# A change to a kernel

A Trainium2 kernel in raw Bass. Each change is traced through the code before it is run; then its result is given, and at the end why.

## The inputs

The reference program's inputs, by name, type and shape:

~~~text
x: float32 [32, 512, 64, 64]
L0_conv_conv1_w: float32 [128, 512]
L0_conv_bn1_g: float32 [128]
L0_conv_bn1_b: float32 [128]
L0_conv_bn1_m: float32 [128]
L0_conv_bn1_v: float32 [128]
L0_conv_q_w: float32 [64, 128]
L0_conv_bnq_g: float32 [64]
L0_conv_bnq_b: float32 [64]
L0_conv_bnq_m: float32 [64]
L0_conv_bnq_v: float32 [64]
L0_conv_k_w: float32 [16, 128]
L0_conv_v_w: float32 [32, 128]
L0_conv_bnv_g: float32 [32]
L0_conv_bnv_b: float32 [32]
L0_conv_bnv_m: float32 [32]
L0_conv_bnv_v: float32 [32]
L0_conv_emb: float32 [16, 15, 15]
L0_conv_bn2_g: float32 [128]
L0_conv_bn2_b: float32 [128]
L0_conv_bn2_m: float32 [128]
L0_conv_bn2_v: float32 [128]
L0_conv_conv3_w: float32 [512, 128]
L0_conv_bn3_g: float32 [512]
L0_conv_bn3_b: float32 [512]
L0_conv_bn3_m: float32 [512]
L0_conv_bn3_v: float32 [512]
~~~

## The kernel

This version passes the check below. Parts that the changes do not touch are left out, as marked.

~~~python
from contextlib import ExitStack
import concourse.bass as bass
from concourse.bass import OrderedEngineSet
from concourse import mybir
F32 = mybir.dt.float32
BF16 = mybir.dt.bfloat16
ALU = mybir.AluOpType
ACT = mybir.ActivationFunctionType
AX_X = mybir.AxisListType.X
P = 128
EPS = 1e-5
GROUPS = 32
R = 15
PAD = (R - 1) // 2
CHUNK = 1024
HALF = 512
NPART = 3
SPLIT = [(0, 0), (0, 1), (0, 2), (1, 0), (1, 1), (2, 0)]
NG = len(SPLIT)
BLK = 8
WROWS = 21
WCOLS = 22
TROWS = 6 * WROWS
UNITS = 6
TILE_OF = [0, 1, 2, 1, 2, 3]
HALF_OF = [0, 0, 0, 1, 1, 1]
VSLOT = [0, 1, 2, 0]
NS = 8
GUARD = 8
BY_DVE = {0: (5, 7), 1: (1, 3, 5), 2: (1, 3), 3: (3,), 4: (3,), 5: (1, 3, 5, 7)}
ACT_SLOTS = [(u, s) for u in range(UNITS) for s in range(NS) if s not in BY_DVE[u]]
DVE_SLOTS = [(u, s) for u in range(UNITS) for s in range(NS) if s in BY_DVE[u]]
STATS_AT = {1: (0, 0, 0, 0, 2, 2, 2, 2), 2: (1, 1, 1, 2, 1, 1, 2, 1), 3: (2, 2, 2, 2, 2, 2, 2, 0)}
VEC_TILES = [0, 2, 3, 6, 9, 12, 15]
POOL_TILES = [n for n in range(16) if n not in VEC_TILES]
NVEC, NPOOL = len(VEC_TILES), len(POOL_TILES)
HEAD = 1
def front_only():
    return ["gm", "gv", "c0", "nb", "c1", "q0", "k0", "c2", "q1", "k1", "c3", "q2", "k2", "q3", "k3", "cl", "cp"]
def lead_names():
    return [f"w0.{s}" for s in range(NS)] + ["r0", "r1"]
def mix_names():
    order = ["c0", "nb", "c1", "q0", "k0", "o0.0", "o0.1", "c2", "q1", "k1", "o0.2", "o0.3", "c3", "q2", "k2", "q3", "k3",
             "o1.0", "o1.1", "o1.2", "o1.3", "cl", "o2.0", "cp", "o2.1", "o2.2", "o2.3"]
    lead = lead_names()
    for t in range(4):
        order += [f"o3.{t}", lead[t]]
    return order + lead[4:]
def lam_names():
    return [f"w{u}.{s}" for u in range(1, UNITS) for s in range(NS)]
def placed(order, first=0):
    out, n = {}, first
    for name in order:
        if name[0] == "w":
            out[name] = int(name[3:]) % 2
        elif name[0] == "r":
            out[name] = int(name[1])
        elif name in ("gm", "gv"):
            out[name] = 1
        elif name.startswith("o3"):
            out[name] = 2 + int(name[3:]) % 2
        elif name == "cp":
            out[name] = out["cl"]
        else:
            out[name] = n % 4
            n += 1
    return out
def lambda_block(nc, x, w1, bn1, wq, bnq, wk, wv, bnv, emb, bn2, w3, bn3, out):
    B, C, H, W = x.shape
    N = H * W
    CT = C // P
    MID = w1.shape[0]
    QC = wq.shape[0]
    DK = wk.shape[0]
    DV = wv.shape[0]
    HEADS = QC // DK
    KV = DV + DK
    NCH = N // CHUNK
    NXB = W // BLK
    NYB = H // BLK
    XM = 10
    WPAD = W + 2 * PAD
    PT = N // P
    CPG = C // GROUPS
    KG = DK * NG
    ROW = NYB * DV
    PIX = BLK * BLK
    assert MID == P and HEADS * DV == P and DV == 32 and NCH == 4 and CT == 4 and HEADS == 4 and PIX == 64
    xv = x.rearrange("b (c p) h w -> b p c (h w)", p=P)
    ov = out.rearrange("b (c p) h w -> b p c (h w)", p=P)
    ctx = ExitStack()
    with ctx:
        def sb(name, shape, dt=F32):
            return ctx.enter_context(nc.sbuf_tensor(name, shape, dt))
        def sem(name):
            return ctx.enter_context(nc.semaphore(name))
        X = sb("X", [P, NCH, CT, CHUNK])
        region = sb("region", [P, 2 * 8192])
        Qt = sb("Qt", [P, HEADS * N], BF16)
        V = sb("V", [P, 3, NXB, ROW])
        S = sb("S", [P, HEADS, HALF])
# ... lines 102 to 110 left out
        E14 = sb("E14", [KG, 36], BF16)
        kS = sb("kS", [P, PT, DK])
        vbias = sb("vbias", [P, DV])
        st = sb("st", [P, CT, 2 * NCH, 6])
# ... lines 115 to 127 left out
        bcur = sb("bcur", [P, CT])
# ... lines 129 to 134 left out
        qD = nc.dram_tensor("q_parts", (QC, NPART, N), BF16, kind="Internal").ap()
        vD = nc.dram_tensor("v_windows", (WPAD, WROWS, ROW), F32, kind="Internal").ap()
        hD = nc.dram_tensor("lambda_sums", (2, NCH, DV, HEADS, HALF), F32, kind="Internal").ap()
        vR = nc.dram_tensor("v_rest", (WPAD, ROW), F32, kind="Internal").ap()
        Q = Qt[0:KG, :].rearrange("p (hc n b) -> p hc n b", hc=HEADS * NCH, n=PIX)
        Qg = Qt[0:KG, :].rearrange("p (h c n b) -> p h c n b", h=HEADS, c=NCH, n=PIX)
        low = Qt[96:96 + WCOLS, :].bitcast(F32)
        Vrem = low[:, 0:NXB * ROW].rearrange("p (xb r) -> p xb r", xb=NXB)
        Wrem = low[:, 2048:4096].rearrange("p (u h b n) -> p u h b n", u=2, h=HEADS, b=64)
        rep = low[0:DK, 4096:4096 + KG]
        clS = low[0:DK, 4096 + KG:4096 + KG + DV]
        Wt = region[:, :].rearrange("p (u h b n) -> p u h b n", u=2, h=HEADS, b=64)
        vS = region[:, 0:PT * DV].rearrange("p (n c) -> p n c", c=DV)
        o1 = 8192
        h1 = region[:, o1:o1 + 2048].rearrange("p (u n) -> p u n", u=2)
        T = [S[:, 0:2, :].rearrange("p h n -> p (h n)"), S[:, 2:4, :].rearrange("p h n -> p (h n)"), h1[:, 0, :], h1[:, 1, :]]
        q0 = region[0:QC, o1 + 2048:o1 + 4096].bitcast(BF16)
        q12 = region[QC:2 * QC, o1 + 2048:o1 + 6144].bitcast(BF16).rearrange("p (a n) -> p a n", a=2)
        vX = region[0:W, o1 + 4096:o1 + 4096 + BLK * XM * DV].rearrange("p (r m v) -> p r m v", r=BLK, m=XM)
        r1 = region[QC:2 * QC, o1 + 6144:o1 + 8192].rearrange("p (u n) -> p u n", u=2)
        o = 0
        w1r = region[:, o:o + C]; o += C
# ... lines 157 to 160 left out
        ident = region[:, o:o + P]; o += P
        rep0 = region[0:DK, o:o + KG].rearrange("k (a g) -> k a g", g=NG); o += KG
        six = region[0:DK, o:o + 2 * NG].rearrange("k (i g) -> k i g", g=NG); o += 2 * NG
        RR = R * R
        emb6 = region[0:KG, o:o + RR]; o += RR
# ... lines 166 to 168 left out
        ring = [ctx.enter_context(nc.psum_tensor(f"ring{i}", [P, CHUNK], F32)) for i in range(4)]
        def bank_of(k):
            return ring[2 + k // 2][:, (k % 2) * HALF:(k % 2 + 1) * HALF]
        setup_in = sem("setup_in")
        setup_mask = sem("setup_mask")
# ... lines 174 to 224 left out
        half_sum = sem("half_sum")
        half_relu = sem("half_relu")
        pool_out = sem("pool_out")
        dve_link = sem("dve_link")
        x_in = [sem(f"x_in{j}") for j in range(NCH)]
        res_in = [sem(f"res_in{j}") for j in range(NCH)]
        out_done = [sem(f"out_done{j}") for j in range(NCH)]
        q_out = [sem(f"q_out{j}") for j in range(NCH)]
        q_in = [sem(f"q_in{j}") for j in range(NCH)]
        v_out = sem("v_out")
        v_in = [sem(f"v_in{t}") for t in range(4)]
# ... lines 236 to 238 left out
        PRO = front_only() + lead_names()
        LAM = lam_names()[:-4] + ["gm"] + lam_names()[-4:-2] + ["gv"] + lam_names()[-2:]
        LAM_END = lam_names()
        MIX = mix_names()
        END = [f"o{n // 4}.{n % 4}" for n in range(16)]
        AT_PRO = placed(PRO)
        AT_MIX = placed(MIX)
        AT_LAM = placed(LAM)
        AT_LAM_END = placed(LAM_END)
        AT_END = {name: n % 4 for n, name in enumerate(END)}
        def moved(name, im):
            if name[0] == "w":
                at = (int(name[1]), int(name[3:]))
                if at in ACT_SLOTS:
                    return [(w_by_act, im * len(ACT_SLOTS) + ACT_SLOTS.index(at) + 1)]
                return [(w_by_dve, im * len(DVE_SLOTS) + DVE_SLOTS.index(at) + 1)]
            if name == "acc2":
                return [(sum_by_act, im * 4 + 3), (sum_by_dve, im * 4 + 3)]
            if name == "acc3":
                return [(sum_by_act, im * 4 + 4), (sum_by_dve, im * 4 + 4)]
            if name[0] == "o":
                n = int(name[1]) * CT + int(name[3:])
                if n in POOL_TILES:
                    return [(half_sum, im * NPOOL + HEAD + POOL_TILES.index(n) + 1)]
                return [(out_ready, im * NVEC + HEAD + VEC_TILES.index(n) + 1)]
            if name in ("gm", "gv", "nb", "r0", "r1", "cl", "cp"):
                s = {"gm": gmean_ready, "gv": gvar_ready, "nb": nb1_ready, "r0": rem_by_act, "r1": rem_by_dve,
                     "cl": cl_ready, "cp": clp_ready}[name]
                return [(s, im + 1)]
            return [({"c": h1_ready, "q": r1_ready, "k": vs_ready}[name[0]], im * NCH + int(name[1]) + 1)]
        def prior(order, at, before):
            holds, out = dict(before), {}
            for name in order:
                out[name] = holds.get(at[name])
                holds[at[name]] = name
            return out
        LAST_LEAD = {0: "r0", 1: "r1"}
        BEFORE_PRO = prior(PRO, AT_PRO, {})
        BEFORE_LAM = prior(LAM, AT_LAM, LAST_LEAD)
        BEFORE_LAM_END = prior(LAM_END, AT_LAM_END, LAST_LEAD)
        BEFORE_MIX = prior(MIX, AT_MIX, {0: "w5.6", 1: "w5.7", 2: "acc2", 3: "acc3"})
        BEFORE_END = prior(END, AT_END, {0: "w5.6", 1: "w5.7", 2: "acc2", 3: "acc3"})
        def image_of(name, b):
            if name[0] in "oa" or (name[0] == "w" and name[1] != "0"):
                return b
            return b + 1
        def image_lam(name, b):
            return b + 1 if name in ("gm", "gv") else b
        block = ctx.enter_context(nc.Block())
        @block.sync
        def _(sp):
            def load_x(im, j):
                sp.dma_start(X[:, j, :, :], xv[im, :, :, j * CHUNK:(j + 1) * CHUNK]).then_inc(x_in[j], 16)
            def reload(b, j):
                sp.dma_start(X[:, j, :, :], xv[b, :, :, j * CHUNK:(j + 1) * CHUNK]).then_inc(res_in[j], 16)
            def store_q(im, j):
                sp.wait_ge(qparts_ready, im * NCH + j + 1)
                cols = slice(j * CHUNK, (j + 1) * CHUNK)
                sp.dma_start(qD[:, 0, cols], q0[:, cols]).then_inc(q_out[j], 16)
                sp.dma_start(qD[:, 1:NPART, cols], q12[:, :, cols]).then_inc(q_out[j], 16)
            def load_q(im, j):
                sp.wait_ge(q_out[j], im * 32 + 32)
                for g, (a, _e) in enumerate(SPLIT):
                    dst = bass.AP(Qt, g * (HEADS * N) + j * CHUNK, [[NG * HEADS * N, DK], [N, HEADS], [1, CHUNK]])
                    sp.dma_start(dst, qD[:, a, j * CHUNK:(j + 1) * CHUNK].rearrange("(h k) n -> k h n", k=DK))\
                        .then_inc(q_in[j], 16)
            def store_v(im):
                sp.wait_ge(vpad_ready, im * 3 + 3)
                sp.wait_ge(vx_ready, im * (3 * NCH) + 3 * NCH)
                for a, n in ((0, 8), (8, 8), (16, 5)):
                    sp.dma_start(vD[PAD:PAD + W, a:a + n, :],
                                 vX[:, 0:n, a // BLK:a // BLK + NYB, :].rearrange("x r m v -> x r (m v)"))\
                        .then_inc(v_out, 16)
                sp.dma_start(vR[PAD:PAD + W, :], vX[:, 5, 2:2 + NYB, :].rearrange("x m v -> x (m v)"))\
                    .then_inc(v_out, 16)
            def load_v(im):
                sp.wait_ge(v_out, im * 64 + 64)
                for t in range(3):
                    src = bass.AP(vD.tensor, t * TROWS * ROW, [[ROW, P], [BLK * WROWS * ROW, NXB], [1, ROW]])
                    sp.dma_start(V[:, t, :, :], src).then_inc(v_in[t], 16)
                sp.dma_start(Vrem, bass.AP(vR.tensor, 0, [[ROW, WCOLS], [BLK * ROW, NXB], [1, ROW]])).then_inc(vrem_in, 16)
            def load_v3(b):
                sp.wait_ge(first_done, b + 1)
                for p0, n, col in ((0, 84, 18), (84, 42, 4)):
                    src = bass.AP(vD.tensor, col * WROWS * ROW, [[ROW, n], [BLK * WROWS * ROW, NXB], [1, ROW]])
                    sp.dma_start(V[p0:p0 + n, 0, :, :], src).then_inc(v_in[3], 16)
            def shuffle(b, i):
                sp.wait_ge(sum_by_act, b * 4 + 2 * i + 2)
                sp.wait_ge(sum_by_dve, b * 4 + 2 * i + 2)
                sp.dma_start(hD[i].rearrange("c v h n -> (c v) (h n)"), S[:, :, :].rearrange("p h n -> p (h n)"))\
                    .then_inc(h_out[i], 16)
                sp.wait_ge(h_out[i], b * 16 + 16)
                for h in range(HEADS):
                    sp.dma_start(h2[h * DV:(h + 1) * DV, :, i, :], hD[i, :, :, h, :].rearrange("c v n -> v c n"))\
                        .then_inc(h_in[i], 16)
            def store_out(b, n):
                j, t = divmod(n, CT)
                if n in POOL_TILES:
                    sp.wait_ge(pool_out, b * NPOOL + HEAD + POOL_TILES.index(n) + 1)
                else:
                    sp.wait_ge(out_ready, b * NVEC + HEAD + VEC_TILES.index(n) + 1)
                sp.dma_start(ov[b, :, t, j * CHUNK:(j + 1) * CHUNK], X[:, j, t, :]).then_inc(out_done[j], 16)
            for j in range(NCH):
                sp.sem_inc(out_done[j], HEAD)
# ... lines 343 to 348 left out
            emb_at = o - 2 * 128 - 2 * RR
            for g in range(NG):
                dst = bass.AP(region, g * 16384 + emb_at, [[NG * 16384, DK], [1, RR]])
                sp.dma_start(dst, emb.rearrange("k a b -> k (a b)")).then_inc(setup_in, 16)
            sp.wait_ge(setup_pool, 1)
            for n, (bn, size) in enumerate([(bn1, MID), (bn2, P), (bnq, QC), (bnv, DV)]):
                for a in range(4):
                    sp.dma_start(par[0:size, a, n:n + 1],
# ... lines 357 to 367 left out
                    n = min(BLK, WROWS - a)
                    sp.dma_start(vD[x0:x0 + PAD, a:a + n, :],
                                 vX[0:PAD, 0:n, 0:NYB, :].rearrange("x r m v -> x r (m v)")).then_inc(setup_vd, 16)
                sp.dma_start(vR[x0:x0 + PAD, :], vX[0:PAD, 0, 0:NYB, :].rearrange("x m v -> x (m v)"))\
                    .then_inc(setup_vd, 16)
            sp.wait_ge(setup_vd, 8 * 16)
            for j in range(NCH):
                store_q(0, j)
                load_q(0, j)
            store_v(0)
            load_v(0)
            def lam(b, last):
                if not last:
                    for j in range(NCH):
                        sp.wait_ge(out_done[j], b * (16 * CT) + HEAD)
                        load_x(b + 1, j)
                load_v3(b)
                shuffle(b, 0)
                shuffle(b, 1)
            with nc.Fori(0, B - 1, engines=OrderedEngineSet([sp.engine]), hint_back_edge=True,
                         head_slot={sp.engine: 0}) as b:
                lam(b, False)
                store_q(b + 1, 0)
                load_q(b + 1, 0)
                store_out(b, 0)
                store_out(b, 1)
                store_q(b + 1, 1)
                load_q(b + 1, 1)
                store_out(b, 2)
                store_q(b + 1, 2)
                store_out(b, 3)
                store_q(b + 1, 3)
                load_q(b + 1, 2)
                load_q(b + 1, 3)
                store_v(b + 1)
                for n in range(4, 8):
                    store_out(b, n)
                load_v(b + 1)
                for n in range(8, 16):
                    store_out(b, n)
            e = B - 1
            for j in range(NCH):
                sp.wait_ge(out_done[j], e * (16 * CT) + HEAD)
                reload(e, j)
            lam(e, True)
            for n in range(16):
                store_out(e, n)
            for j in range(NCH):
                sp.wait_ge(out_done[j], B * 16 * CT + HEAD)
        N_SETUP_IN = 16 * (5 + NG + 16 + 4 * CT)
        @block.tensor
        def _(pe):
            def take(at, before, name, image, b):
                last = before[name]
                if last is not None:
                    for s, value in moved(last, image(last, b)):
                        pe.wait_ge(s, value)
                return ring[at[name]]
            def taps(u, xo, yo):
                v = int(yo == BLK - 1)
                if TILE_OF[u] == 3:
                    return E3[:, v, xo - 4, GUARD - yo:GUARD - yo + TROWS]
                e0 = GUARD + (6 * TILE_OF[u] - xo + 3) * WROWS - yo
                return Ep[:, v, e0:e0 + TROWS]
            def weights(dst, u, s):
                for i in range(4):
                    pix = 4 * s + i
                    xo, yo = 4 * HALF_OF[u] + pix // BLK, pix % BLK
                    last = nc.tensor.matmul(dst[0:TROWS, i * 256:(i + 1) * 256], taps(u, xo, yo),
                                            Q[:, :, xo * BLK + yo, :], start=(i % 2 == 0), stop=True,
                                            skip_group_check=True)
                last.then_inc(w_full, 1)
            def weights_rest(dst, half):
                for i in range(4):
                    xo = 4 * half + i
                    last = nc.tensor.matmul(dst[96:96 + WCOLS, i * 256:(i + 1) * 256], E14[:, 7 - xo:7 - xo + WCOLS],
                                            Q[:, :, xo * BLK + BLK - 1, :], start=(i % 2 == 0), stop=True,
                                            skip_group_check=True)
                last.then_inc(rem_full, 1)
            def front(name, dst, im):
                kind, j = name[0], int(name[1])
                if kind == "c":
                    for hh in range(2):
                        for c in range(CT):
                            last = nc.tensor.matmul(dst[:, hh * HALF:(hh + 1) * HALF], w1e[:, c, :],
                                                    X[:, j, c, hh * HALF:(hh + 1) * HALF],
                                                    start=(c == 0), stop=(c == CT - 1))
                    last.then_inc(c_full, 1)
                elif kind == "q":
                    pe.wait_ge(h1_ready, im * NCH + j + 1)
                    for hh in range(2):
                        last = nc.tensor.matmul(dst[0:QC, hh * HALF:(hh + 1) * HALF], wqT[:, :],
                                                h1[:, j % 2, hh * HALF:(hh + 1) * HALF], start=True, stop=True)
                    last.then_inc(q_full, 1)
                else:
                    for i in range(CHUNK // P):
                        last = nc.tensor.matmul(dst[:, i * KV:(i + 1) * KV], h1[:, j % 2, i * P:(i + 1) * P],
                                                wkvT[:, :], start=True, stop=True)
                    last.then_inc(k_full, 1)
            def small(name, dst, im):
# ... lines 468 to 471 left out
                elif name == "nb":
# ... lines 473 to 475 left out
                    last.then_inc(nb_full, 1)
                elif name == "cl":
                    for i in range(PT):
                        last = nc.tensor.matmul(dst[96:96 + DK, 0:DV], kS[:, i, :], vS[:, i, :],
                                                start=(i == 0), stop=(i == PT - 1))
                    last.then_inc(cl_full, 1)
# ... lines 482 to 484 left out
            def wait_for(name, im):
# ... lines 486 to 489 left out
                elif name == "c0":
                    pe.wait_ge(w1e_ready, im + 1)
                    for i in range(NCH):
                        pe.wait_ge(x_in[i], im * 16 + 16)
                elif name == "cl":
                    pe.wait_ge(soft_ready, im * NCH + NCH)
                elif name == "cp":
                    pe.wait_ge(cl_ready, im + 1)
                elif name == "w0.0":
                    for j in range(NCH):
                        pe.wait_ge(q_in[j], im * (16 * NG) + 16 * NG)
            def conv3(name, dst):
                j, t = int(name[1]), int(name[3:])
                for yb in range(2):
                    src = h2[:, j, :, yb * 256:(yb + 1) * 256].rearrange("p u (s n) -> p s u n", n=4)
                    last = nc.tensor.matmul(dst[:, yb * HALF:(yb + 1) * HALF], w3T[:, t, :], src, start=True, stop=True)
                last.then_inc(o_full, 1)
            def step(at, before, name, image, b):
# ... lines 508 to 514 left out
                elif name[0] == "w":
                    weights(dst, int(name[1]), int(name[3:]))
                elif name in ("r0", "r1"):
                    weights_rest(dst, int(name[1]))
                elif name in ("gm", "gv", "nb", "cl", "cp"):
                    small(name, dst, im)
                else:
                    front(name, dst, im)
            def content(half):
                for k in range(4):
                    for c in range(NCH):
                        nc.tensor.matmul(bank_of(k)[c * DV:(c + 1) * DV, :]
                                         .rearrange("p (b h n) -> p h n b", b=4, h=HEADS), CLp[:, :],
                                         Qg[:, :, c, half * 32:half * 32 + 32, 4 * k:4 * k + 4],
                                         start=True, stop=False, skip_group_check=True)
            def rest(half, i):
                for g in range(4 * i, 4 * i + 4):
                    for c in range(NCH):
                        dst = bank_of(g // 4)[c * DV:(c + 1) * DV, (g % 4) * P:(g % 4 + 1) * P]
                        yb, xb = 2 * c + g // 8, g % 8
                        nc.tensor.matmul(dst.rearrange("p (h x y) -> p h x y", h=HEADS, x=4)[:, :, :, BLK - 1],
                                         Vrem[:, xb, yb * DV:(yb + 1) * DV], Wrem[:, half, :, c * 16 + g, :],
                                         start=False, stop=False, skip_group_check=True)
            def lam(b, with_next):
                before = BEFORE_LAM if with_next else BEFORE_LAM_END
                for u in range(UNITS):
                    t = TILE_OF[u]
                    for i in range(4):
                        if u < UNITS - 1:
                            for s in (2 * i, 2 * i + 1):
                                name = f"w{u + 1}.{s}"
                                weights(take(AT_LAM, before, name, image_lam, b), u + 1, s)
                        if i == 0:
                            if u == 0:
                                pe.wait_ge(half_sum, b * NPOOL + HEAD)
                                pe.wait_ge(out_ready, b * NVEC + HEAD)
                                pe.wait_ge(clp_ready, b + 1)
                            if u == 3:
                                pe.wait_ge(sum_by_act, b * 4 + 2)
                                pe.wait_ge(sum_by_dve, b * 4 + 2)
                            if u in (0, 3):
                                content(HALF_OF[u])
                            if u == 1:
                                pe.wait_ge(vrem_in, b * 16 + 16)
                                pe.wait_ge(rem_by_act, b + 1)
                                pe.wait_ge(rem_by_dve, b + 1)
                            if u < 3:
                                pe.wait_ge(v_in[t], b * 16 + 16)
                            elif t == 3:
                                pe.wait_ge(v_in[3], b * 32 + 32)
                            pe.wait_ge(w_by_act, b * len(ACT_SLOTS) + sum(a[0] <= u for a in ACT_SLOTS))
                            pe.wait_ge(w_by_dve, b * len(DVE_SLOTS) + sum(a[0] <= u for a in DVE_SLOTS))
                        for g in range(4 * i, 4 * i + 4):
                            for c in range(NCH):
                                yb, xb = 2 * c + g // 8, g % 8
                                last = nc.tensor.matmul(bank_of(i)[c * DV:(c + 1) * DV, (g % 4) * P:(g % 4 + 1) * P],
                                                        V[0:TROWS, VSLOT[t], xb, yb * DV:(yb + 1) * DV],
                                                        Wt[0:TROWS, u % 2, :, c * 16 + g, :],
                                                        start=False, stop=(u % 3 == 2), skip_group_check=True)
                        if u % 3 == 1:
                            rest(HALF_OF[u], i)
                        if u % 3 == 2:
                            last.then_inc(sum_full, 1)
                        elif u == 0 and i == 3:
                            last.then_inc(first_done, 1)
                        if with_next and (u, i) == (UNITS - 2, 1):
                            step(AT_LAM, before, "gm", image_lam, b)
                        if with_next and (u, i) == (UNITS - 2, 2):
                            step(AT_LAM, before, "gv", image_lam, b)
# ... lines 584 to 594 left out
            def at_image(name, b):
                return b
            for name in PRO:
                step(AT_PRO, BEFORE_PRO, name, at_image, 0)
# ... lines 599 to 610 left out
        def move_weights(engine_copy, at, u, s):
            src = ring[at][0:TROWS, :].rearrange("p (n hb) -> p hb n", n=4)
            dst = Wt[0:TROWS, u % 2, :, :, 4 * s:4 * s + 4].rearrange("p h b n -> p (h b) n")
            return engine_copy(dst, src)
        def move_rest(engine_copy, at, half):
            src = ring[at][96:96 + WCOLS, :].rearrange("p (n hb) -> p hb n", n=4)
            return engine_copy(Wrem[:, half, :, :, :].rearrange("p h b n -> p (h b) n"), src)
        def move_sums(engine_copy, k):
            src = bank_of(k).rearrange("p (g h x y) -> p g h y x", g=4, h=HEADS, x=4)
            dst = S[:, :, (k // 2) * 256:(k // 2 + 1) * 256].rearrange("p h (y b x) -> p b h y x", y=BLK, x=4)
            return engine_copy(dst[:, 4 * (k % 2):4 * (k % 2) + 4, :, :, :], src)
        @block.scalar
        def _(act):
            def bn2_relu(b, j):
                if j == 0:
                    for i in range(2):
                        act.wait_ge(h_in[i], b * 64 + 64)
                part = h2[:, j, :, :].rearrange("p u n -> p (u n)")
                nc.scalar.activation(part, part, ACT.Relu, bias=pbi[:, 1:2], scale=psc[:, 1:2]).then_inc(h2_ready, 1)
            def softmax_exp(im, j):
                cols = slice(j * (CHUNK // P), (j + 1) * (CHUNK // P))
                act.wait_ge(kmax_done, im * NCH + j + 1)
                nc.scalar.activation(kS[:, cols, :], kS[:, cols, :], ACT.Exp).then_inc(kexp_done, 1)
            def spread_v(im, j):
                act.wait_ge(vs_ready, im * NCH + j + 1)
                a = 2 * j
                even = vS[0:W, :, :].rearrange("p (a i) v -> p i a v", i=4)
                odd = vS[W:2 * W, :, :].rearrange("p (a i) v -> p i a v", i=4)
                nc.scalar.copy(vX[:, 0:8:2, a + 1:a + 3, :], odd[:, :, a:a + 2, :]).then_inc(vx_ready, 1)
                nc.scalar.copy(vX[:, 1:7:2, a + 1:a + 3, :], even[:, 1:4, a:a + 2, :]).then_inc(vx_ready, 1)
                nc.scalar.copy(vX[:, 7, a:a + 2, :], even[:, 0, a:a + 2, :]).then_inc(vx_ready, 1)
            def relu_half(b, n):
                i = POOL_TILES.index(n)
                act.wait_ge(half_sum, b * NPOOL + HEAD + i + 1)
                nc.scalar.activation(T[i % 4], T[i % 4], ACT.Relu,
                                     bias=bcur[:, n % CT:n % CT + 1]).then_inc(half_relu, 1)
            def slot(at, im, u, s):
                act.wait_ge(w_full, im * (UNITS * NS) + u * NS + s + 1)
                move_weights(nc.scalar.copy, at, u, s).then_inc(w_by_act, 1)
            def sums(b, half, k):
                act.wait_ge(sum_full, b * 8 + half * 4 + k + 1)
                if k == 0:
                    if half == 0:
                        act.wait_ge(pool_out, b * NPOOL + HEAD)
                    else:
                        act.wait_ge(h_out[0], b * 16 + 16)
                move_sums(nc.scalar.copy, k).then_inc(sum_by_act, 1)
            def lam(b, with_next):
                act.wait_ge(v_out, b * 64 + 64)
                act.wait_ge(pool_out, b * NPOOL + HEAD)
                if with_next:
                    nc.scalar.activation(early[:, :], gvar[:, :], ACT.Sqrt)
                for u in range(UNITS):
                    if u < UNITS - 1:
                        for s in range(NS):
                            if (u + 1, s) in ACT_SLOTS:
                                slot(AT_LAM[f"w{u + 1}.{s}"], b, u + 1, s)
                            if u == 2 and s == 4:
                                sums(b, 0, 0)
                            if u == 2 and s == 7:
                                sums(b, 0, 2)
                            if with_next and (u, s) == (UNITS - 2, 6):
                                sqrt_of_var(b + 1)
                    else:
                        sums(b, 1, 0)
                        sums(b, 1, 2)
            def front(name, at, im, with_reload):
                kind, j = name[0], int(name[1])
                src = ring[at[name]]
                if kind == "c":
                    if j == 0:
                        act.wait_ge(nb1_ready, im + 1)
                    if j >= 2:
                        act.wait_ge(k_full, im * NCH + j - 1)
                    act.wait_ge(c_full, im * NCH + j + 1)
                    nc.scalar.activation(h1[:, j % 2, :], src[:, :], ACT.Relu, bias=nb1[:, 0:1]).then_inc(h1_ready, 1)
                    if with_reload:
                        act.dma_start(X[:, j, :, :], xv[im - 1, :, :, j * CHUNK:(j + 1) * CHUNK]).then_inc(res_in[j], 16)
                elif kind == "q":
                    act.wait_ge(q_full, im * NCH + j + 1)
                    for yb in range(2):
                        psum = src[0:QC, yb * HALF:(yb + 1) * HALF].rearrange("p (y b x) -> p x y b", y=BLK, x=BLK)
                        dst = q0[:, j * CHUNK:(j + 1) * CHUNK].rearrange("p (x y u b) -> p u x y b", x=BLK, y=BLK, u=2)
                        last = nc.scalar.activation(dst[:, yb, :, :, :], psum, ACT.Identity, bias=pbi[0:QC, 2:3])
                    last.then_inc(qh_ready, 1)
                else:
                    act.wait_ge(r1_ready, im * NCH + j + 1)
                    nc.scalar.copy(q12[:, 0, j * CHUNK:(j + 1) * CHUNK], r1[:, j % 2, :]).then_inc(qm_done, 1)
                    spread_v(im, j)
                    softmax_exp(im, j)
            def lead(name, at, im):
                if name[0] == "r":
                    if name == "r0":
                        act.wait_ge(rem_full, im * 2 + 1)
                        move_rest(nc.scalar.copy, at[name], 0).then_inc(rem_by_act, 1)
                elif (0, int(name[3:])) in ACT_SLOTS:
                    slot(at[name], im, 0, int(name[3:]))
            def keys_out(at, im):
                act.wait_ge(cl_full, im + 1)
                nc.scalar.copy(clS, ring[at["cl"]][96:96 + DK, 0:DV]).then_inc(cl_ready, 1)
            def sqrt_of_var(im):
                act.wait_ge(gvar_ready, im + 1)
                nc.scalar.activation(rstd[:, :], gvar[:, :], ACT.Sqrt).then_inc(sqrt_done, 1)
            act.wait_ge(setup_dve, 1)
            nc.scalar.activation(psc[:, :], par[:, 3, :], ACT.Sqrt).then_inc(setup_act, 1)
            sqrt_of_var(0)
            act.wait_ge(setup_vd, 8 * 16)
            for name in PRO:
                if name[0] in "wr":
                    lead(name, AT_PRO, 0)
                elif name == "cl":
                    keys_out(AT_PRO, 0)
                elif name[0] in "cqk" and name[1] in "0123":
                    front(name, AT_PRO, 0, False)
            with nc.Fori(0, B - 1, engines=OrderedEngineSet([act.engine]), hint_back_edge=True,
                         head_slot={act.engine: 0}) as b:
                lam(b, True)
                late = []
                for name in MIX:
                    if name[0] in "wr":
                        lead(name, AT_MIX, b + 1)
                    elif name == "cl":
                        keys_out(AT_MIX, b + 1)
                    elif name[0] in "cqk" and name[1] in "0123":
                        front(name, AT_MIX, b + 1, True)
                    for n in late:
                        relu_half(b, n)
                    late = []
                    if name == "c0":
                        bn2_relu(b, 0)
                        bn2_relu(b, 1)
                    if name == "k0":
                        bn2_relu(b, 2)
                        bn2_relu(b, 3)
                    if name[0] == "o" and int(name[1]) * CT + int(name[3:]) in POOL_TILES:
                        late.append(int(name[1]) * CT + int(name[3:]))
                assert not late
            lam(B - 1, False)
            for j in range(NCH):
                bn2_relu(B - 1, j)
            for n in POOL_TILES:
                relu_half(B - 1, n)
        @block.vector
        def _(dve):
            class Chain:
                def __init__(self, base):
                    self.base, self.n = base, 0
                def __call__(self, ins):
                    self.n += 1
                    ins.then_inc(dve_link, 1)
                    dve.wait_ge(dve_link, self.base + self.n)
            def newton(chain, v, r, t):
                for _ in range(2):
                    chain(nc.vector.tensor_tensor(t, r, r, ALU.mult))
                    chain(nc.vector.tensor_tensor(t, t, v, ALU.mult))
                    chain(nc.vector.tensor_scalar(t, t, -0.5, 1.5, ALU.mult, ALU.add))
                    chain(nc.vector.tensor_tensor(r, r, t, ALU.mult))
            def stats_part(im, n):
                j, hh, c = n // 8, n // 4 % 2, n % 4
                if n % 8 == 0:
                    dve.wait_ge(x_in[j], im * 16 + 16)
                return nc.vector.bn_stats(st[:, c, 2 * j + hh, :], X[:, j, c, hh * HALF:(hh + 1) * HALF])
            def gn_aggregate(chain, last, im):
                chain(last)
                nc.vector.memset(gtmp[:, :], 0.0)
                for c in range(CT):
                    done = nc.vector.bn_aggr(mv[:, c, :], st[:, c, :, :].rearrange("p a s -> p (a s)"))
                done.then_inc(stats_ready, 1)
            def gn_mean(chain, at, im):
                dve.wait_ge(gm_full, im + 1)
                nc.vector.tensor_copy(gmean[:, :], ring[at["gm"]][:, 0:CT]).then_inc(gmean_ready, 1)
                dve.wait_ge(gmean_ready, im + 1)
                chain(nc.vector.tensor_tensor(gtmp[:, :], mv[:, :, 0], gmean[:, :], ALU.subtract))
                chain(nc.vector.tensor_tensor(gtmp[:, :], gtmp[:, :], gtmp[:, :], ALU.mult))
                nc.vector.tensor_tensor(gve[:, :], gtmp[:, :], mv[:, :, 1], ALU.add).then_inc(gve_ready, 1)
            def gn_var(at, im):
                dve.wait_ge(gv_full, im + 1)
                nc.vector.tensor_scalar(gvar[:, :], ring[at["gv"]][:, 0:CT], EPS, None, ALU.add).then_inc(gvar_ready, 1)
# ... lines 789 to 797 left out
            def gn_bias(at, im):
                dve.wait_ge(nb_full, im + 1)
                nc.vector.tensor_tensor(nb1[:, :], pbi[:, 0:1], ring[at["nb"]][:, 0:1], ALU.subtract).then_inc(nb1_ready, 1)
            def keep_for_output(chain):
                chain(nc.vector.tensor_copy(rcur[:, :], rstd[:, :]))
                chain(nc.vector.tensor_scalar(r1cur[:, :], rstd[:, :], 1.0, None, ALU.add))
                chain(nc.vector.tensor_copy(bcur[:, :], bnew[:, :]))
            def slot(at, im, u, s):
                dve.wait_ge(w_full, im * (UNITS * NS) + u * NS + s + 1)
                move_weights(nc.vector.tensor_copy, at, u, s).then_inc(w_by_dve, 1)
            def sums(b, half, k):
                dve.wait_ge(sum_full, b * 8 + half * 4 + k + 1)
                if k == 1:
                    if half == 0:
                        dve.wait_ge(pool_out, b * NPOOL + HEAD)
                    else:
                        dve.wait_ge(h_out[0], b * 16 + 16)
                move_sums(nc.vector.tensor_copy, k).then_inc(sum_by_dve, 1)
            def lam(chain, b, with_next):
                n = 0
                dve.wait_ge(v_out, b * 64 + 64)
                dve.wait_ge(pool_out, b * NPOOL + HEAD)
                for u in range(UNITS):
                    if u < UNITS - 1:
                        for s in range(NS):
                            if (u + 1, s) in DVE_SLOTS:
                                slot(AT_LAM[f"w{u + 1}.{s}"], b, u + 1, s)
                            if with_next and (u, s) == (UNITS - 2, 3):
                                gn_mean(chain, AT_LAM, b + 1)
                            if with_next and (u, s) == (UNITS - 2, 5):
                                gn_var(AT_LAM, b + 1)
                            if u == 2 and s == 6:
                                sums(b, 0, 1)
                            if u == 3 and s == 0:
                                sums(b, 0, 3)
                            if with_next and u in STATS_AT:
                                for _ in range(STATS_AT[u][s]):
                                    last = stats_part(b + 1, n)
                                    n += 1
                                    if n == 8 * NCH:
                                        gn_aggregate(chain, last, b + 1)
                    else:
                        if with_next:
                            assert n == 8 * NCH
                            gn_rstd(chain, b + 1)
                        sums(b, 1, 1)
                        sums(b, 1, 3)
            def k_chunk(j):
                n = CHUNK // P
                k, m = kS[:, j * n:(j + 1) * n, :], kst[:, j * n:(j + 1) * n]
                return k, m, m.unsqueeze(2).to_broadcast([P, n, DK])
            def softmax_sum(chain, im, j):
                k, m, spread = k_chunk(j)
                dve.wait_ge(kexp_done, im * NCH + j + 1)
                chain(nc.vector.reduce_sum(m, k, AX_X))
                chain(nc.vector.reciprocal(m, m))
                nc.vector.tensor_tensor(k, k, spread, ALU.mult).then_inc(soft_ready, 1)
            def front(chain, name, at, im):
                kind, j = name[0], int(name[1])
                src = ring[at[name]]
                if kind == "q":
                    if j:
                        softmax_sum(chain, im, j - 1)
                    dve.wait_ge(q_full, im * NCH + j + 1)
                    dve.wait_ge(qh_ready, im * NCH + j + 1)
                    if j >= 2:
                        dve.wait_ge(qparts_ready, im * NCH + j - 1)
                    for yb in range(2):
                        psum = src[0:QC, yb * HALF:(yb + 1) * HALF].rearrange("p (y b x) -> p x y b", y=BLK, x=BLK)
                        hi = q0[:, j * CHUNK:(j + 1) * CHUNK].rearrange("p (x y u b) -> p u x y b", x=BLK, y=BLK, u=2)
                        low = r1[:, j % 2, :].rearrange("p (x y u b) -> p u x y b", x=BLK, y=BLK, u=2)
                        last = nc.vector.scalar_tensor_tensor(low[:, yb, :, :, :], psum, pbi[0:QC, 2:3],
                                                              hi[:, yb, :, :, :], ALU.add, ALU.subtract)
                    last.then_inc(r1_ready, 1)
                elif kind == "k":
                    dve.wait_ge(k_full, im * NCH + j + 1)
                    n = CHUNK // P
                    kv = src[:, 0:n * KV].rearrange("p (n c) -> p n c", c=KV)
                    chain(nc.vector.tensor_copy(kS[:, j * n:(j + 1) * n, :], kv[:, :, DV:KV]))
                    nc.vector.tensor_tensor(vS[:, j * n:(j + 1) * n, :], kv[:, :, 0:DV],
                                            vbias[:, :].unsqueeze(1).to_broadcast([P, n, DV]),
                                            ALU.add).then_inc(vs_ready, 1)
                    k, m, spread = k_chunk(j)
                    chain(nc.vector.reduce_max(m, k, AX_X))
                    nc.vector.tensor_tensor(k, k, spread, ALU.subtract).then_inc(kmax_done, 1)
# ... lines 883 to 891 left out
            def output(chain, name, at, b):
# ... lines 893 to 898 left out
                if n in POOL_TILES:
                    i = POOL_TILES.index(n)
                    if i >= 4:
                        dve.wait_ge(pool_out, b * NPOOL + HEAD + i - 3)
                    elif i < 2:
                        dve.wait_ge(h_out[1], b * 16 + 16)
                    nc.vector.scalar_tensor_tensor(T[i % 4], X[:, j, t, :], rcur[:, t:t + 1],
                                                   src[:, :], ALU.mult, ALU.add).then_inc(half_sum, 1)
                else:
# ... lines 908 to 911 left out
                    nc.vector.scalar_tensor_tensor(X[:, j, t, :], src[:, :], bcur[:, t:t + 1], X[:, j, t, :],
                                                   ALU.add, ALU.max).then_inc(out_ready, 1)
            def lead(name, at, im):
                if name == "w0.0":
                    dve.wait_ge(vx_ready, im * (3 * NCH) + 3 * NCH)
                if name[0] == "r":
                    if name == "r1":
                        dve.wait_ge(rem_full, im * 2 + 2)
                        move_rest(nc.vector.tensor_copy, at[name], 1).then_inc(rem_by_dve, 1)
                elif (0, int(name[3:])) in DVE_SLOTS:
                    slot(at[name], im, 0, int(name[3:]))
            def mixed(chain, order, at, b, im):
                for name in order:
                    if name[0] in "wr":
                        lead(name, at, im)
                    elif name[0] == "o":
                        output(chain, name, at, b)
                    elif name == "nb":
                        gn_bias(at, im)
                    elif name == "cp":
                        content(chain, name, at, im)
                    elif name[0] in "qk":
                        front(chain, name, at, im)
                        if name == "k3":
                            softmax_sum(chain, im, NCH - 1)
# ... lines 937 to 966 left out
            by_dx = Esel.rearrange("p (a b) -> p b a", a=R)
            for i, rows in ((0, R), (1, R - 1)):
                dst = Ep[:, i, GUARD + 3 * WROWS:GUARD + (3 + R) * WROWS].rearrange("p (b a) -> p b a", a=WROWS)
                chain(nc.vector.tensor_copy(dst[:, :, 0:rows], by_dx[:, :, 0:rows]))
            nc.vector.tensor_copy(E14[:, 7:7 + R], Esel[:, (R - 1) * R:R * R])
            for i in range(2):
                for xo in range(4, 8):
                    for n, col, length in ((0, 18, 84), (84, 4, 42)):
                        e0 = GUARD + (col - xo + 3) * WROWS
                        last = nc.vector.tensor_copy(E3[:, i, xo - 4, GUARD + n:GUARD + n + length],
                                                     Ep[:, i, e0:e0 + length])
            chain(last)
            dve.wait_ge(setup_pe, 1)
            nc.vector.tensor_copy(w1T[:, :, :].rearrange("p c n -> p (c n)"), ring[0][:, 0:HALF])
            nc.vector.tensor_copy(w3T[:, :, :].rearrange("p c n -> p (c n)"), ring[0][:, HALF:2 * HALF])
            nc.vector.tensor_copy(wqT[:, :], ring[1][:, 0:QC])
            nc.vector.tensor_copy(wkvT[:, :], ring[1][:, QC:QC + KV])
            chain(nc.vector.tensor_copy(vbias[:, :], ring[1][:, P:P + DV]))
            for n in range(8 * NCH):
                last = stats_part(0, n)
            gn_aggregate(chain, last, 0)
            gn_mean(chain, AT_PRO, 0)
            gn_var(AT_PRO, 0)
            gn_rstd(chain, 0)
            mixed(chain, PRO, AT_PRO, 0, 0)
            keep_for_output(chain)
            pre = chain.n
            LOOP_LINKS = 37
            with nc.Fori(0, B - 1, engines=OrderedEngineSet([dve.engine]), hint_back_edge=True,
                         head_slot={dve.engine: 0}) as b:
                chain = Chain(b * LOOP_LINKS + pre)
                lam(chain, b, True)
                mixed(chain, MIX, AT_MIX, b, b + 1)
                keep_for_output(chain)
                assert chain.n == LOOP_LINKS, chain.n
            chain = Chain((B - 1) * LOOP_LINKS + pre)
            lam(chain, B - 1, False)
            mixed(chain, END, AT_END, B - 1, B)
        @block.gpsimd
        def _(pool):
            nc.gpsimd.memset(par[:, :, :], 1.0).then_inc(setup_pool, 1)
            nc.gpsimd.memset(ident, 0.0).then_inc(setup_pool, 1)
            pool.wait_ge(setup_pool, 2)
            nc.gpsimd.affine_select(out=ident, in_=ident, compare_op=ALU.not_equal, fill=1.0, base=0,
                                    pattern=[[-1, P]], channel_multiplier=1).then_inc(setup_pool, 1)
            nc.gpsimd.memset(six, 0.0).then_inc(setup_gp, 1)
            n = 1
            for i in range(2):
                for gg in range(NG):
                    if SPLIT[gg][1] > i:
                        pool.wait_ge(setup_gp, n)
                        nc.gpsimd.memset(six[:, i, gg:gg + 1], -1.0).then_inc(setup_gp, 1)
                        n += 1
            pool.wait_ge(setup_gp, n)
            nc.gpsimd.memset(rep0, 0.0).then_inc(setup_pool, 1)
            pool.wait_ge(setup_pool, 4)
            nc.gpsimd.affine_select(out=rep0, in_=rep0, compare_op=ALU.not_equal, fill=1.0, base=0,
                                    pattern=[[-1, DK], [0, NG]], channel_multiplier=1).then_inc(setup_gp, 1)
            nc.gpsimd.memset(grp[:, :], 1.0 / CPG).then_inc(setup_gp, 1)
            n += 2
            gv = grp[:, :].rearrange("p (a c) -> p a c", c=CPG)
            pool.wait_ge(setup_gp, n)
            nc.gpsimd.affine_select(out=gv, in_=gv, compare_op=ALU.is_ge, fill=0.0, base=0,
                                    pattern=[[-CPG, P // CPG], [0, CPG]], channel_multiplier=1).then_inc(setup_gp, 1)
            n += 1
            pool.wait_ge(setup_gp, n)
            nc.gpsimd.affine_select(out=gv, in_=gv, compare_op=ALU.is_ge, fill=0.0, base=CPG - 1,
                                    pattern=[[CPG, P // CPG], [0, CPG]], channel_multiplier=-1).then_inc(setup_pool, 1)
            def pad_v(im, after, value):
                pool.wait_ge(after, value)
                pool.wait_ge(pool_out, im * NPOOL + HEAD)
                pool.sem_inc(vpad_turn, 1)
                nc.gpsimd.memset(vX[:, 0:7, 0, :], 0.0).then_inc(vpad_ready, 1)
                nc.gpsimd.memset(vX[:, 7, 8, :], 0.0).then_inc(vpad_ready, 1)
                nc.gpsimd.memset(vX[:, 0:6, 9, :], 0.0).then_inc(vpad_ready, 1)
            def split_q(im, j):
                cols = slice(j * CHUNK, (j + 1) * CHUNK)
                pool.wait_ge(qm_done, im * NCH + j + 1)
                nc.gpsimd.tensor_tensor(q12[:, 1, cols], r1[:, j % 2, :], q12[:, 0, cols], ALU.subtract)\
                    .then_inc(qparts_ready, 1)
            def add_x(b, n):
                j, t = divmod(n, CT)
                i = POOL_TILES.index(n)
                pool.wait_ge(half_relu, b * NPOOL + i + 1)
                nc.gpsimd.tensor_tensor(X[:, j, t, :], X[:, j, t, :], T[i % 4], ALU.add).then_inc(pool_out, 1)
            def mixed(b):
                last, outs = "v", 0
                for name in MIX:
                    if name[0] == "k":
                        if last == "v":
                            pool.wait_ge(vpad_ready, b * 3 + 6)
                        elif last == "o":
                            pool.wait_ge(pool_out, b * NPOOL + HEAD + outs)
                        split_q(b + 1, int(name[1]))
                        last = "k"
                    elif name[0] == "o" and int(name[1]) * CT + int(name[3:]) in POOL_TILES:
                        if last == "k":
                            pool.wait_ge(qparts_ready, (b + 1) * NCH + splits)
                        elif last == "v":
                            pool.wait_ge(vpad_ready, b * 3 + 6)
                        add_x(b, int(name[1]) * CT + int(name[3:]))
                        last, outs = "o", outs + 1
                    if name[0] == "k":
                        splits = int(name[1]) + 1
# ... lines 1071 to 1082 left out
_IN = ["x"] + ["L0_conv_" + n for n in (
    "conv1_w bn1_g bn1_b bn1_m bn1_v q_w bnq_g bnq_b bnq_m bnq_v k_w v_w bnv_g bnv_b bnv_m bnv_v emb "
    "bn2_g bn2_b bn2_m bn2_v conv3_w bn3_g bn3_b bn3_m bn3_v").split()]
def kernel(**inputs):
# ... lines 1087 to 1091 left out
    for name in _IN:
        a = np.ascontiguousarray(inputs[name])
        arrays[name + "_dram"] = a
        ap[name.replace("L0_conv_", "")] = nc.dram_tensor(name + "_dram", a.shape, mybir.dt.from_np(a.dtype),
                                                          kind="ExternalInput").ap()
    out = nc.dram_tensor("out_dram", inputs["x"].shape, F32, kind="ExternalOutput").ap()
# ... lines 1098 to 1100 left out
    got = run_bass_kernel_spmd(nc, [arrays], core_ids=[0])
    return got.results[0]["out_dram"]
~~~

## The check

Each version is built for the chip and then run in the instruction-level simulator with its race detector on. The run must end, and the outputs must be finite and agree with the reference within bounds. A version can fail by a data race, a semaphore race, a deadlock, NaN or inf, wrong values, a read of memory that it has not written, or a refusal by the build. The simulator fills memory that was never written with NaN and refuses most reads of bytes that still belong to an earlier tile.

## Change 1, to the kernel above

~~~diff
--- before.py
+++ after.py
@@ -27,7 +27,7 @@
 VSLOT = [0, 1, 2, 0]
 NS = 8
 GUARD = 8
-BY_DVE = {0: (5, 7), 1: (1, 3, 5), 2: (1, 3), 3: (3,), 4: (3,), 5: (1, 3, 5, 7)}
+BY_DVE = {0: (3, 5), 1: (1, 3, 5), 2: (1, 3), 3: (3,), 4: (3,), 5: (1, 3, 5, 7)}
 ACT_SLOTS = [(u, s) for u in range(UNITS) for s in range(NS) if s not in BY_DVE[u]]
 DVE_SLOTS = [(u, s) for u in range(UNITS) for s in range(NS) if s in BY_DVE[u]]
 STATS_AT = {1: (0, 0, 0, 0, 2, 2, 2, 2), 2: (1, 1, 1, 2, 1, 1, 2, 1), 3: (2, 2, 2, 2, 2, 2, 2, 0)}
@@ -38,14 +38,14 @@
 def front_only():
     return ["gm", "gv", "c0", "nb", "c1", "q0", "k0", "c2", "q1", "k1", "c3", "q2", "k2", "q3", "k3", "cl", "cp"]
 def lead_names():
-    return [f"w0.{s}" for s in range(NS)] + ["r0", "r1"]
+    return ["w0.0", "w0.1", "w0.2", "w0.3", "r0", "r1", "w0.4", "w0.5", "w0.6", "w0.7"]
 def mix_names():
     order = ["c0", "nb", "c1", "q0", "k0", "o0.0", "o0.1", "c2", "q1", "k1", "o0.2", "o0.3", "c3", "q2", "k2", "q3", "k3",
-             "o1.0", "o1.1", "o1.2", "o1.3", "cl", "o2.0", "cp", "o2.1", "o2.2", "o2.3"]
-    lead = lead_names()
+             "o1.0", "o1.1", "o1.2", "o1.3", "cl", "o2.0", "cp", "o2.1", "o2.2", "w0.0", "o2.3", "w0.1"]
+    lead = lead_names()[2:]
     for t in range(4):
-        order += [f"o3.{t}", lead[t]]
-    return order + lead[4:]
+        order += [f"o3.{t}", lead[2 * t], lead[2 * t + 1]]
+    return order
 def lam_names():
     return [f"w{u}.{s}" for u in range(1, UNITS) for s in range(NS)]
 def placed(order, first=0):
@@ -57,7 +57,7 @@
             out[name] = int(name[1])
         elif name in ("gm", "gv"):
             out[name] = 1
-        elif name.startswith("o3"):
+        elif name.startswith("o3") or name in ("o2.2", "o2.3"):
             out[name] = 2 + int(name[3:]) % 2
         elif name == "cp":
             out[name] = out["cl"]
@@ -272,7 +272,7 @@
                 out[name] = holds.get(at[name])
                 holds[at[name]] = name
             return out
-        LAST_LEAD = {0: "r0", 1: "r1"}
+        LAST_LEAD = {0: "w0.6", 1: "w0.7"}
         BEFORE_PRO = prior(PRO, AT_PRO, {})
         BEFORE_LAM = prior(LAM, AT_LAM, LAST_LEAD)
         BEFORE_LAM_END = prior(LAM_END, AT_LAM_END, LAST_LEAD)
@@ -398,12 +398,11 @@
                 store_out(b, 3)
                 store_q(b + 1, 3)
                 load_q(b + 1, 2)
-                load_q(b + 1, 3)
                 store_v(b + 1)
-                for n in range(4, 8):
+                for n in range(4, 7):
                     store_out(b, n)
                 load_v(b + 1)
-                for n in range(8, 16):
+                for n in range(7, 16):
                     store_out(b, n)
             e = B - 1
             for j in range(NCH):
@@ -705,6 +704,12 @@
                         move_rest(nc.scalar.copy, at[name], 0).then_inc(rem_by_act, 1)
                 elif (0, int(name[3:])) in ACT_SLOTS:
                     slot(at[name], im, 0, int(name[3:]))
+            def load_q(im, j):
+                act.wait_ge(q_out[j], im * 32 + 32)
+                for g, (a, _e) in enumerate(SPLIT):
+                    dst = bass.AP(Qt, g * (HEADS * N) + j * CHUNK, [[NG * HEADS * N, DK], [N, HEADS], [1, CHUNK]])
+                    act.dma_start(dst, qD[:, a, j * CHUNK:(j + 1) * CHUNK].rearrange("(h k) n -> k h n", k=DK))\
+                        .then_inc(q_in[j], 16)
             def keys_out(at, im):
                 act.wait_ge(cl_full, im + 1)
                 nc.scalar.copy(clS, ring[at["cl"]][96:96 + DK, 0:DV]).then_inc(cl_ready, 1)
@@ -731,6 +736,7 @@
                         lead(name, AT_MIX, b + 1)
                     elif name == "cl":
                         keys_out(AT_MIX, b + 1)
+                        load_q(b + 1, NCH - 1)
                     elif name[0] in "cqk" and name[1] in "0123":
                         front(name, AT_MIX, b + 1, True)
                     for n in late:
~~~

### Trace

1. The diff, hunk by hunk.
- `BY_DVE[0]` goes from `(5, 7)` to `(3, 5)`. This alters `ACT_SLOTS`, `DVE_SLOTS` and the counts of `w_by_act` and `w_by_dve`.
- `lead_names` puts `r0`, `r1` between `w0.3` and `w0.4`.
- `mix_names` puts `w0.0` after `o2.2`, `w0.1` after `o2.3`, and two lead names after each `o3.t`.
- `placed` sends `o2.2` to ring 2 and `o2.3` to ring 3.
- `LAST_LEAD` becomes `w0.6`, `w0.7`.
- On sync, `load_q(b + 1, 3)` leaves the loop, and `load_v` moves ahead of `store_out(b, 7)`.
- On scalar, a new `load_q` writes Qt, waits on `q_out[3]`, increments `q_in[3]`, and is called after `keys_out`.

2. Slot counts. Unit 0 on ACT is now 0,1,2,4,6,7 and on DVE 3,5. ACT meets them in the order w0.0, w0.1, w0.2, r0, w0.4, w0.6, w0.7, so `ACT_SLOTS.index` grows with program order. DVE meets w0.3, r1, w0.5, likewise ascending. `w_full` counts `u * NS + s + 1`, and PE issues s = 0..7 in order. `rem_full` counts r0 then r1. Per-unit totals stay 6 and 2, so PE's `sum(a[0] <= u ...)` still fits.

3. Ring placement in MIX, by hand. c0 0, nb 1, c1 2, q0 3, k0 0, o0.0 1, o0.1 2, c2 3, q1 0, k1 1, o0.2 2, o0.3 3, c3 0, q2 1, k2 2, q3 3, k3 0, o1.0 1, o1.1 2, o1.2 3, o1.3 0, cl 1, o2.0 2, cp 1, o2.1 3, o2.2 2, w0.0 0, o2.3 3, w0.1 1, o3.0 2, w0.2 0, w0.3 1, o3.1 3, r0 0, r1 1, o3.2 2, w0.4 0, w0.5 1, o3.3 3, w0.6 0, w0.7 1. Does each reuse wait for the former reader? `prior` computes it from the same table:
- w0.0 follows o1.3 (tile 7, `half_sum`).
- w0.1 follows cp (`clp_ready`).
- o2.2 follows o2.0, and o2.3 follows o2.1.
- o3.0 follows o2.2.
- r0 follows w0.2, and r1 follows w0.3.
- w0.4 follows r0: `rem_by_act` at image b+1 gives b + 2, and ACT increments once per image, so image b+1 brings it to b + 2.

The rings end with w0.6 and w0.7, exactly the new `LAST_LEAD`. `image_lam` gives b there, which is the image whose w0 was made before `lam(b)`. Had `LAST_LEAD` stayed at r0 and r1, w1.0 would overwrite w0.6 too early.

4. Prologue. PRO is the front followed by the new leads. k3 is on ring 0, cl and cp on ring 1, so w0.0 waits `vs_ready` and w0.1 waits `clp_ready`. The last holders are again w0.6 and w0.7. The prologue keeps `load_q(0, 3)` on sync, which supplies image 0.

5. Does the early w0.0 overwrite live bytes? `Wt` half 0 is region columns 0..8191, and `vS` is columns 0..1023 of it. Readers of `vS` are cl on PE and `spread_v` on ACT. PE issues cl before w0.0, and the Trainium skill's TensorE page says matmuls start and complete in program order, so `w_full` implies that cl has finished. ACT's own reads are ordered before its w0 copies by a chain of waits: ACT raises `kexp_done` after `spread_v`, DVE awaits it before it raises `soft_ready`, PE awaits that before cl, and ACT's w0 copies wait for `w_full`. DVE's first write is w0.3, and DVE passes `lead("w0.0")` earlier, where it waits `vx_ready` for all 12 copies. DVE wrote `vS` before `vs_ready`, which ACT awaited in `spread_v`. h1, q0, q12, vX and r1 lie from column 8192 on, outside unit 0. The DVE `content` for cp is left out, so its operands are not judged, but w0.1 waits for `clp_ready`. For the old weights, PE's reads of half 0 in u = 4 precede w0.0 on PE.

6. Accumulation bits with r0, r1 in the middle. `weights_rest` writes 96..117; its i = 0 and i = 2 starts clear quadrant 3 of each bank, and i = 1, 3 find clear columns. Then w0.4 writes 126 partitions with `start` on i = 0, 2, which clears four quadrants. No leftover sum is added.

7. The new DMA on ACT. Who writes qD before it? `act.wait_ge(q_out[j], im * 32 + 32)` needs both 16-increments of sync's `store_q(b + 1, 3)`, so the full counts arrived. Destination Qt partitions are 0..95 (g + 6k, k < 16; KG must be at most 96 for `low` at 96), clear of Vrem, Wrem and clS. Is PE done with image b's Q? qparts for image b+1 descends from `h1_ready` and c matmuls issued after `lam(b)` on PE. Six DMAs add 96 to `q_in[3]`, and w0.0 waits `im * 96 + 96`, reachable only with all six done. Image 0's come from sync and later ones from ACT, but image b+2's are issued after qparts of b+2, which descends from PE work after that wait. `store_q(b + 2, 3)` overwrites qD by the same chain, after the loads landed. A plain load on the ACT queue is HWDGE with no cast, and legal.

8. Cycle hunt, first trip b = 0. ACT at cl needs `cl_full`, then `q_out[3]` at 64.
- Sync reaches `store_q(1, 3)` after `store_out` 0..3. Tiles 0, 2, 3 are vector tiles; tile 1 needs ACT's relu after c2, well before cl.
- The fourth qparts needs Pool's split after ACT's k3, also before cl.
- ACT holds back relu of tile 7 until after the load. Who needs tile 7? DVE's tile 13 (i = 7, `pool_out` HEAD + 4), far later. Tile 10 needs tile 4 and tile 11 needs tile 5, both relu'd before cl.

PE at w0.0 waits `q_in[2]`, which sync issues right after `store_q(1, 3)`, and `q_in[3]` from ACT at cl; neither sits behind w0.0.

9. The rest of that hunt. ACT's w0.0 precedes its relu of tile 10, and w0.1 precedes relu of tile 11. PE's w0.0 needs DVE on tile 7, which waits on no Pool slot (i = 3). w0.1 needs cp and follows o2.3 on PE, whose ring needs DVE's tile 9. DVE's tile 14 needs Pool's tile 8, whose relu follows cp. r0 needs w0.2 moved by ACT, one name group earlier. `late` is empty at the end: tile 14's relu runs after w0.4, and o3.3 is tile 15, a vector tile. The last and middle trips repeat these offsets.

10. Sync's move of `load_v`. It now follows tiles 4, 5, 6. V and Vrem were last read by PE in `lam(b)`, and `store_v` before it waits `vx_ready`, which descends from k3 on PE after that. Stores 7..15 are all still issued, so `out_done` totals hold.

11. DVE links. MIX has the same names, and q, k, cp keep their order. The printed parts call `chain` per name, so 37 is expected to hold; `output`'s hidden lines cannot be checked, though no tile is added.

12. Weighing. The riskiest new access is w0.0's early write over `vS`, closed by `w_full` after cl and by `vx_ready` on DVE. Next is the ACT load into Qt, closed by the `q_out[3]` wait and PE's `q_in` wait. No fault was found, so the forecast is a pass, with the hidden lines of `step`, `content` and `output` as remaining doubt.

Verdict before the run: it passes the check (chance of passing: 88 in 100).

### Result

The version failed with a data race.

~~~text
RaceCondition: Single-core race (core 0)
WRITE(bcur) without proper synchronization with prior op READ(bcur) which is Activation instruction #136, but this WRITE is only synchronized with Activation instructions through #135.
Prior Instruction I-3162 : ACT Activation wait:S[half_sum]>=R[Activation_tmp_3159] out=[dt.float32@region_set+9216:[[16384, 128], [1, 1024]]] in=[dt.float32@region_set+9216:[[16384, 128], [1, 1024]], dt.float32@bcur_set+1:[[4, 128], [1, 1]], 1, 0] func=ActivationFunctionType.Relu  update:S[half_relu]++1
Current Instruction I-4018 : DVE TensorCopy wait:S[dve_link]>=R[DVE_tmp_4015] out=[dt.float32@bcur_set:[[4, 128], [1, 4]]] in=[dt.float32@bnew_set:[[4, 128], [1, 4]]]  update:S[dve_link]++1
~~~

## Trying a fix

DVE I-4018 is `keep_for_output`'s copy into `bcur`; it is covered only through ACT #135. The prior read, I-3162 (#136), is the relu of tile 13: `region` column 9216 is `T[3]`, bias column 1. ACT runs it after moving r0, and tile 14's after w0.4. DVE's last slot, w0.5, follows w0.4 on PE, whose ring wait covers r0's move, so neither relu. Before, DVE's closing r1 followed w0.6, whose wait for w0.4's move covered both. The `lead_names` and `mix_names` reordering, with `BY_DVE[0]` losing slot 7, removed that cover. A repair must order all nine `NPOOL` relus before the copy. A `half_relu` wait before the loop's call does so and keeps the new order; the prologue's call has no earlier relu.

~~~diff
--- before.py
+++ after.py
@@ -1004,4 +1004,5 @@
                 lam(chain, b, True)
                 mixed(chain, MIX, AT_MIX, b, b + 1)
+                dve.wait_ge(half_relu, b * NPOOL + NPOOL)
                 keep_for_output(chain)
                 assert chain.n == LOOP_LINKS, chain.n
~~~

ACT raises `half_relu` nine times per image, so the count covers tiles 13 and 14 alike. Both inputs are ready before DVE waits, and ACT's path to tile 14's relu needs only w0.4, which depends on no later DVE work, so no cycle is seen. The next image's increments follow DVE's later `half_sum`. `LOOP_LINKS` stays 37. The remaining risk is a second race hidden behind this one, perhaps around the moved queue load. Chance of passing: 88 in 100.

The patched version passed the check.

The run confirms the fault and its cure: DVE now waits for all nine relus before `bcur` is overwritten, and the rest of the change is kept. The patched version was not run on a chip. The wait also holds back the copies into `rcur` and `r1cur`, which no relu reads, so their overlap with the last relus is given up. The prologue and the `END` pass need no such wait.

## Why change 1 failed

The Trainium skill's overview page says engines run in parallel and synchronize only through semaphores, so an overwrite needs a wait that covers the other engine's last read. `bcur` had no wait of its own: ring reuse on PE had supplied that order as a by-product. A chip is exposed too: if the copy wins, a relu takes the next image's bias; how often that happens was not measured.

The trace in hindsight. No step visited `bcur`. Step 2 checked the new `BY_DVE` and lead order only for slot counts and each engine's slot order ("PE's `sum(a[0] <= u ...)` still fits"). Step 11 looked at the loop's tail only for `LOOP_LINKS`, passing over `keep_for_output` and what it overwrites. It was assumed that moving w0.7 from vector to scalar and `r1` forward removed no order that another buffer used.

The printed code gave the warning: between scalar's read and vector's write, no printed line of vector waits on `half_relu` or a late `pool_out`; tile 14's output waits only for HEAD + 5, tile 8. Step 9 even placed tile 14's relu after w0.4 without asking which vector wait follows it.

Step 12's forecast of a pass was therefore false. Its ranking weighed only new accesses, while the write of `bcur` was an old access that had lost its cover. Steps 2 and 3 hold on recount for the slot counts and the ring table; the patched version passes with both unchanged.

To carry over. When a change reorders work or moves it from one engine to another, as with the PSUM evacuations here, list what each engine overwrites afterwards, and find the wait, or chain of waits, that still covers every other engine's last read of it.
